# A change to a kernel

A Trainium2 kernel in raw Bass. Each change is traced through the code before it is run; then its result is given, and at the end why.

## The inputs

From the reference program:

~~~python
kernel_name = 'mk_decoder_preln_d2_seqx_r4_c517d3'
~~~

The reference program's inputs, by name, type and shape:

~~~text
x: float32 [16, 112, 256]
ctx_1024: float32 [16, 375, 256]
mask_Bx1x1xS2_bk0: bool [16, 1, 1, 375]
L0_attn_W_qkvf: float32 [1024, 256]
L0_attn_W_conv: float32 [16, 16, 4]
L0_attn_W_proj: float32 [256, 256]
L0_attn_W_ff1: float32 [256, 1024]
L0_attn_W_ff2: float32 [1024, 256]
L0_attn_ln1_g: float32 [256]
L0_attn_ln1_b: float32 [256]
L0_attn_ln2_g: float32 [256]
L0_attn_ln2_b: float32 [256]
L0_xattn_Wq: float32 [256, 256]
L0_xattn_bq: float32 [256]
L0_xattn_Wk: float32 [256, 256]
L0_xattn_bk: float32 [256]
L0_xattn_Wv: float32 [256, 256]
L0_xattn_bv: float32 [256]
L0_xattn_Wo: float32 [256, 256]
L0_xattn_bo: float32 [256]
L0_xattn_m_k: float32 [1, 64, 256]
L0_xattn_m_v: float32 [1, 64, 256]
L0_ffn_router_w: float32 [8, 256]
L0_ffn_w_fc: float32 [8, 1024, 256]
L0_ffn_w_proj: float32 [8, 256, 1024]
L0_ffn_shared_fc: float32 [1024, 256]
L0_ffn_shared_proj: float32 [256, 1024]
L1_attn_qkv_w: float32 [768, 256]
L1_attn_qkv_b: float32 [768]
L1_attn_out_w: float32 [256, 256]
L1_attn_out_b: float32 [256]
L1_attn_gate_w: float32 [256, 256]
L1_attn_gate_b: float32 [256]
L1_attn_pos_bias: float32 [40, 16]
L1_attn_scale_embed: float32 [40, 16]
L1_attn_if_gain: float32 [16]
L1_xattn_Wq: float32 [256, 256]
L1_xattn_bq: float32 [256]
L1_xattn_Wk: float32 [256, 256]
L1_xattn_bk: float32 [256]
L1_xattn_Wv: float32 [256, 256]
L1_xattn_bv: float32 [256]
L1_xattn_Wo: float32 [256, 256]
L1_xattn_bo: float32 [256]
L1_ffn_clip_x: float32 [1]
L1_ffn_clip_down: float32 [1]
L1_ffn_w_gate: float32 [704, 256]
L1_ffn_w_up: float32 [704, 256]
L1_ffn_w_down: float32 [256, 704]
~~~

## The kernel

This version passes the check below. Parts that the changes do not touch are left out, as marked.

~~~python
from contextlib import ExitStack
import numpy as np
import concourse.bass as bass
from concourse import mybir
F32 = mybir.dt.float32
BF16 = mybir.dt.bfloat16
U8 = mybir.dt.uint8
ALU = mybir.AluOpType
ACT = mybir.ActivationFunctionType
X = mybir.AxisListType.X
P = 128
NB, T, D = 16, 112, 256
# ... lines 13 to 15 left out
H, HD = 16, 16
HG = 4
NG = H // HG
# ... lines 19 to 25 left out
KC = 110
# ... lines 27 to 53 left out
    def after(self, step, k=0):
        return self.sem, step.times(self.per, AHEAD * self.per + k + 1)
# ... lines 56 to 60 left out
    def after(self, step):
        half = At(step.const // 2, [(r, c // 2) for r, c in step.regs])
        return self.sem(step), half.times(16 * self.per, 16 * self.per)
# ... lines 64 to 72 left out
def batch_steps(eng, step):
    step(At(0), mid=False, end=False)
    step(At(1), end=False)
# ... lines 76 to 78 left out
    step(At(NB), now=False)
    step(At(NB + 1), now=False, mid=False)
# ... lines 81 to 115 left out
def layer_norm(nc, stage, ns, psum, averager, src, dst, eps, gb=None):
# ... lines 117 to 186 left out
def perceptrons(nc, stage, psum, hT, accT, w_up, w_down, func, combine=None):
    nx = w_up.shape[0]
    gelu = func == ACT.Gelu
    with Scope(nc, stage) as s:
# ... lines 191 to 203 left out
        added = s.counter("added", 1)
# ... lines 205 to 214 left out
        def _(sp):
            def load(x, weighted):
# ... lines 217 to 222 left out
                if weighted:
                    if x.regs or x.const:
                        sp.wait_ge(*added.after(n - (GROUPS + 1)))
# ... lines 226 to 235 left out
        def _(pe):
            up_ready.start(pe)
            hidden_read.start(pe)
            def step(n, x, u, g, weighted):
# ... lines 240 to 246 left out
                pe.wait_ge(*(added if gelu else part_ready).after(n - 1))
# ... lines 248 to 268 left out
        @block.vector
        def _(dve):
            if not gelu:
                hidden_ready.start(dve)
                part_ready.start(dve)
            added.start(dve)
            def step(n, x, u, g, weighted):
                t = bass.ds(g * G, G)
                if not gelu:
                    for m in range(M8):
                        dve.wait_ge(*act_done.after(n, m))
                        dve.wait_ge(*hidden_read.after(n - 1, m))
                        nc.vector.tensor_tensor(hidden[:, m], relu[:, m % 2], relu[:, m % 2], ALU.mult).then_inc(hidden_ready.sem, 1)
                dve.wait_ge(*hidden_read.after(n, M8 - 1))
                dve.wait_ge(*added.after(n - 1))
                both = psum[:, 4:4 + C, 0:G]
                if gelu:
                    nc.vector.tensor_tensor(accT[:, :, t], accT[:, :, t], both, ALU.add).then_inc(added.sem, 1)
                    return
                if weighted:
                    dve.wait_ge(*weighed.after(x))
                    w = weight[:, u, t].unsqueeze(1).broadcast_to([P, C, G])
                    nc.vector.tensor_tensor(part[:], both, w, ALU.mult).then_inc(part_ready.sem, 1)
                    dve.wait_ge(*part_ready.after(n))
                    nc.vector.tensor_tensor(accT[:, :, t], accT[:, :, t], part[:], ALU.add).then_inc(added.sem, 1)
                else:
                    nc.vector.tensor_tensor(accT[:, :, t], accT[:, :, t], both, ALU.add).then_inc(part_ready.sem, 1)
                    dve.wait_ge(*part_ready.after(n))
                    dve.sem_inc(added.sem, 1)
            perceptron_steps(dve, step)
def add_into(nc, stage, dst, src):
    with Scope(nc, stage) as s:
        block = s.block()
        @block.vector
        def _(dve):
            nc.vector.tensor_tensor(dst[:], dst[:], src[:], ALU.add)
class Units:
    def __init__(self, s, units):
        self.all = units
        self.bank = {name: b for name, b, _ in units}
        self.reader = {name: eng for name, _, eng in units}
        self.made = s.counter("product_made", len(units))
        self.order = {name: k for k, (name, _, _) in enumerate(units)}
        self.read = {}
        for eng in ("act", "dve"):
            named = [name for name, _, e in units if e == eng]
            read = s.counter(f"product_read_by_{eng}", len(named)) if named else None
            self.read.update((name, (read, k)) for k, name in enumerate(named))
    def start_reads(self, eng, which):
        for sig in {sig for name, (sig, _) in self.read.items() if self.reader[name] == which}:
            sig.start(eng)
    def after_made(self, name, n):
        return self.made.after(n, self.order[name])
    def after_read(self, name, n):
        sig, k = self.read[name]
        return sig.after(n, k)
    def bank_before(self, name):
# ... lines 326 to 340 stand in the diff
    NS = 8 if memory else NG
    NT = H if memory else NG
    KEYS = NKEY if memory else T
# ... lines 344 to 350 stand in the diff
    with Scope(nc, stage) as s:
        hb = s.sb("hb", [P, 2, C, T])
        ctx = s.sb("ctx", [P, 2, C, NCTX]) if ctxT is not None else None
        qT = s.sb("qT", [P, 2, NG, T])
        kT = s.sb("kT", [P, 2, NG, NCTX + MEM if memory else T])
        v = s.sb("v", [P, 2, CHUNKS, H, 32])
        rowmax = s.sb("rowmax", [T, 2, H])
        negmax = s.sb("negmax", [T, 2, H]) if memory else None
        probs = s.sb("probs", [T, 2, H, KEYS])
        turned = s.sb("turned", [P, 4, 4, T])
        mixT = s.sb("mixT", [P, 2, NG * T])
        rden = s.sb("rden", [P, 2, NG * T])
        names = [x for x in w if x not in ("m_k", "m_v")]
        wt = {x: s.sb(x, list(w[x][1])) for x in names}
        if future:
            fT = s.sb("fT", [P, 2, C, T])
            qm = s.sb("qm", [T, 2, D])
            upT = s.sb("upT", [P, 2, C, FUT, T])
            vf = s.sb("vf", [T, 2, FUT, D])
            qk = s.sb("qk", [T, FUT, D])
            fscore = s.sb("fscore", [T, 2, FUT, H])
            fmax = s.sb("fmax", [T, 2, H])
            fprob = s.sb("fprob", [T, 2, FUT, H])
            weighted = s.sb("weighted", [T, FUT, D])
            fmix = s.sb("fmix", [T, 2, H, 32])
        if offset:
            factor = s.sb("factor", [T, 2, H, T])
            bias = s.sb("bias", [T, H, T])
        if memory:
            mk = s.sb("mk", [P, NG, MEM])
            mv = s.sb("mv", [MEM, H, HD])
            mvs = s.sb("mvs", [MEM, H, 32])
        units = Units(s, UNITS[kind])
        n_in = 1 + (ctxT is not None) + offset
        inputs = s.loads("inputs_loaded", n_in)
        factors = s.loads("factors_loaded", 1)
        scored = s.counter("scored", NS)
        maxed = s.counter("maxed", NS)
        shifted = s.counter("shifted", NS)
        probs_ready = s.counter("probs_ready", NS)
        tile_turned = s.counter("tile_turned", NT)
        turned_act = s.counter("turned_copied_by_act", NT // 2)
        turned_dve = s.counter("turned_copied_by_dve", NT // 2)
        mixed_in = s.counter("mixed_in", NT)
        dve_step = s.counter("dve_step", 6) if future else s.counter("scaled", NS) if offset else None
        biased = s.counter("biased", NS) if offset else None
        mix_copied = s.counter("mix_copied", 1)
        spread = s.counter("denominators_spread", 1)
        logged = s.counter("denominators_logged", 1)
        inverted = s.counter("denominators_inverted", 1)
        normed = s.counter("mix_normed", 1)
        gated = s.counter("mix_gated", 1) if offset else normed
        projected = s.counter("projected", 1)
        added = s.counter("added", 1)
        max_with_future = s.counter("max_with_future", NS) if future else None
        fexp = s.counter("future_exps", 1) if future else None
        ready = s.chain("ready")
        with nc.Block() as block:
            @block.sync
            def _(sp):
                for x in names:
                    ready.inc(sp.dma_start(wt[x][:], w[x][0]), 16)
                if offset:
                    ready.inc(sp.dma_start(bias[:], skewed["bias"]), 16)
                if memory:
# ... lines 416 to 419 left out
            def _(dve):
                nc.vector.memset(v[:], 1.0)
                if future:
                    nc.vector.memset(fmix[:], 1.0)
                if memory:
                    nc.vector.memset(probs[:, :, :, NKEY - 1:NKEY], 0.0)
                    nc.vector.memset(mvs[:], 1.0)
        if memory:
            with nc.Block() as block:
                @block.vector
                def _(dve):
                    for u in range(2):
                        nc.vector.tensor_scalar(kT[:, u, :, S2:S2 + MEM], mk[:], HD ** 0.5, None, ALU.mult)
                    nc.vector.tensor_scalar(mvs[:, :, 0:HD], mv[:], MEM ** 0.5, None, ALU.mult)
            with nc.Block() as block:
                @block.sync
                def _(sp):
                    first = S2 - 3 * KC
                    for u in range(2):
                        ready.inc(sp.dma_start(v[first:first + MEM, u, 3], mvs[:]), 16)
                    sp.wait_ge(ready.sem, ready.n)
        def slot_heads(j):
            return [2 * j, 2 * j + 1] if memory else [HG * c + j for c in range(NG)]
        def heads_view(ap, j):
            return ap[:, 2 * j:2 * j + 2] if memory else ap.rearrange("p (c j) -> p j c", j=HG)[:, j]
        def turn_tiles(i):
            if memory:
                return [(i, c) for c in range(4)]
            return [(HG * c + i, 0) for c in range(NG)]
        def last_slot(i):
            return i // 2 if memory else i
        block = s.block()
        @block.sync
        def _(sp):
            with sp.Fori(0, NB // 2) as i:
                for u in range(2):
                    n = At(u, [(i, 2)])
                    sp.wait_ge(*units.after_made(units.all[-1][0], n - 2))
                    sp.dma_start(hb[:, u], hT[:, :, tok(n)]).then_inc(inputs.sem(n), 16)
                    if ctxT is not None:
                        src = ctxT[bass.ds(n.times(1), 1)].rearrange("o (c p) s -> p (o c) s", p=P)[:, :, 0:NCTX]
                        sp.dma_start(ctx[:, u], src).then_inc(inputs.sem(n), 16)
                    if offset:
                        start = sp.snap(n.times(H * T * T, T - 1))
                        sp.wait_ge(*dve_step.after(n - 2, NS - 1))
                        src = bass.AP(skewed["dram"].tensor, start, [[T - 1, T], [T * T, H], [1, T]])
                        sp.dma_start(factor[:, u], src).then_inc(factors.sem(n), 16)
                        sp.dma_start(qT[:, u], qT_all[:, :, tok(n)]).then_inc(inputs.sem(n), 16)
        @block.tensor
        def _(pe):
            for x in (units.made, scored, tile_turned, mixed_in, spread, projected):
                x.start(pe)
            src_kv = ctx if ctxT is not None else hb
            def product(parts):
                for out, terms in parts:
                    for k, (a, b) in enumerate(terms):
                        mm = nc.tensor.matmul(out, a, b, start=k == 0, stop=k == len(terms) - 1)
                mm.then_inc(units.made.sem, 1)
            def front(n):
                u = n.parity
                pe.wait_ge(*inputs.after(n))
                for name, b, _ in units.all:
                    before = units.bank_before(name)
                    if before:
# ... lines 484 to 490 stand in the diff
                        product([(out[:, g * T:(g + 1) * T],
                                           [(wt["w" + name][:, c, g * P:(g + 1) * P], src[:, u, c, 0:T]) for c in range(C)])
                                          for g in range(NG)])
                    elif memory and name[0] == "k":
                        g = int(name[1])
                        product([(out[:, 0:S2], [(wt["wk"][:, c, g * P:(g + 1) * P], ctx[:, u, c, :]) for c in range(C)]
                                           + [(const["maskrow"][0:1, :], const["masked"][0:1, bass.ds(n.times(S2), S2)])])])
                    elif memory and name[0] == "v":
                        k0 = int(name[1]) * KC
                        rows = min(KC, S2 - k0)
                        product([(out[0:rows, 0:D], [(ctx[:, u, c, k0:k0 + rows], wt["wv"][:, c, :]) for c in range(C)])])
                    elif name == "v":
                        product([(out[0:T, 0:D], [(src_kv[:, u, c, 0:T], wt["wv"][:, c, :]) for c in range(C)])])
                    elif name == "f":
                        product([(out[:, m * T:(m + 1) * T],
                                           [(wt["wf"][:, c, m * P:(m + 1) * P], hb[:, u, c, :]) for c in range(C)]) for m in range(C)])
                    elif name == "qm":
                        product([(out[0:T, 0:D], [(hb[:, u, c, :], wt["wqm"][:, c, :]) for c in range(C)])])
                    elif name[:2] == "up":
                        m = int(name[2])
                        if m == 0:
                            pe.wait_ge(*units.after_read("f", n))
                        product([(out[:, f * T:(f + 1) * T], [(wt["conv"][:, f, :], fT[:, u, m, :])]) for f in range(FUT)])
                    else:
                        if name == "kf0":
                            pe.wait_ge(*units.after_read("up1", n))
                        half = int(name[2])
                        wx = wt["wkm" if name[0] == "k" else "wv"]
                        product([(out[0:T, f * D:(f + 1) * D],
                                           [(upT[:, u, c, 2 * half + f, :], wx[:, c, :]) for c in range(C)]) for f in range(2)])
            def scores(n, j):
                u = n.parity
                if j == 0:
                    for name in ("q", "k", "k3"):
                        if name in units.reader:
                            pe.wait_ge(*units.after_read(name, n))
                if memory:
                    pe.wait_ge(*probs_ready.after(n if j >= 2 else n - 1, (j - 2) % NS))
                    for b, h in enumerate(slot_heads(j)):
                        r = 32 * (h % HG)
                        mm = nc.tensor.matmul(psum[0:T, 2 * (j % 2) + b, 0:S2 + MEM], qT[r:r + 32, u, h // HG, :], kT[r:r + 32, u, h // HG, :], start=True, stop=True)
                else:
                    pe.wait_ge(*(dve_step if offset else shifted).after(n - 1, j))
                    if not offset:
                        nc.tensor.matmul(psum[0:T, j, 0:G], identb[0:T, 0:T], maskb[:], start=True, stop=False, skip_group_check=True)
                    for c, h in enumerate(slot_heads(j)):
                        r = 32 * j
# ... lines 538 to 558 stand in the diff
                        for g in range(NG):
                            nc.tensor.matmul(psum[:, 7, g * T:(g + 1) * T], fmix[:, u, HG * g:HG * (g + 1)].rearrange("p h e -> p (h e)"),
                                             ident[0:T, 0:T], start=g == 0, stop=False, skip_group_check=True)
                wait_for = turned_act if i % 2 == 0 else turned_dve
                pe.wait_ge(*wait_for.after(n, i // 2))
                for k, (h, c) in enumerate(turn_tiles(i)):
                    g, r = h // HG, 32 * (h % HG)
                    mm = nc.tensor.matmul(psum[r:r + 32, 7, g * T:(g + 1) * T], v[0:KR, u, c, h, :], turned[0:KR, i % 4, k, :],
                                          start=c == 0 and not future, stop=c == CHUNKS - 1, skip_group_check=future)
                mm.then_inc(mixed_in.sem, 1)
            def spread_denominators(n, last):
                pe.wait_ge(*units.after_read(units.last_in(6), At(NB - 1) if last else n + 2))
                pe.wait_ge(*added.after(n - 1))
                pe.wait_ge(*mix_copied.after(n))
                nc.tensor.matmul(psum[:, 6, 0:NG * T], const["spreader"][:], mixT[:, n.parity], start=True, stop=True).then_inc(spread.sem, 1)
            def output(n):
                pe.wait_ge(*gated.after(n))
                pe.wait_ge(*inverted.after(n))
                for m in range(C):
                    for g in range(NG):
                        mm = nc.tensor.matmul(psum[:, 6, m * T:(m + 1) * T], wt["wo"][:, g, m * P:(m + 1) * P], mixT[:, n.parity, g * T:(g + 1) * T],
                                              start=g == 0, stop=g == NG - 1)
                mm.then_inc(projected.sem, 1)
            def step(n, now=True, mid=True, end=True):
# ... lines 583 to 602 stand in the diff
            units.start_reads(act, "act")
            for x in [probs_ready, turned_act, mix_copied, logged, inverted] + ([fexp] if future else []):
                x.start(act)
            nc.scalar.preload_act_table_set("natural_log_exp_and_others")
            def read(name, n, out, in_, **how):
                act.wait_ge(*units.after_made(name, n))
                nc.scalar.activation(out, in_, ACT.Identity if "bias" in how else ACT.Copy, **how).then_inc(units.read[name][0].sem, 1)
            def front(n):
                u = n.parity
                for name, b, eng in units.all:
                    if eng != "act":
                        continue
                    if memory:
                        if name == "k0":
                            act.wait_ge(*scored.after(n - 2, NS - 1))
                        g = int(name[1])
                        read(name, n, kT[:, u, g, 0:S2], psum[:, b, 0:S2], bias=wt["bk"][:, g:g + 1])
                        continue
                    if name == "q":
                        act.wait_ge(*scored.after(n - 2, NS - 1))
                        read(name, n, qT[:, u], psum[:, b, 0:G].rearrange("p (g t) -> p g t", g=NG), scale=HD ** -0.5)
                    elif name == "k":
                        read(name, n, kT[:, u], psum[:, b, 0:G].rearrange("p (g t) -> p g t", g=NG))
                    elif name == "f":
                        act.wait_ge(*units.after_made("vf1", n - 2))
                        read(name, n, fT[:, u], psum[:, b, 0:C * T].rearrange("p (c t) -> p c t", c=C))
                    elif name == "v":
                        act.wait_ge(*mixed_in.after(n - 2, NT - 1))
                        read(name, n, v[0:T, u, 0, :, 0:HD], psum[0:T, b, 0:D].rearrange("p (h d) -> p h d", h=H))
                    elif name == "qm":
                        act.wait_ge(*units.after_read("kf1", n - 2))
                        read(name, n, qm[:, u], psum[0:T, b, 0:D])
                    elif name[:2] == "up":
                        read(name, n, upT[:, u, int(name[2])], psum[:, b, 0:G].rearrange("p (f t) -> p f t", f=FUT))
                    else:
                        if name == "vf0":
                            act.wait_ge(*dve_step.after(n - 2, 4))
                        k = int(name[2])
                        read(name, n, vf[:, u, 2 * k:2 * k + 2], psum[0:T, b, :].rearrange("p (f d) -> p f d", f=2))
            def exps(n, j):
                u = n.parity
                if memory:
                    act.wait_ge(*shifted.after(n, j))
                    act.wait_ge(*tile_turned.after(n - 2, 2 * j + 1))
                    for b, h in enumerate(slot_heads(j)):
                        e = nc.scalar.activation(probs[:, u, h, 0:S2 + MEM], psum[0:T, 2 * (j % 2) + b, 0:S2 + MEM], ACT.Exp, bias=negmax[:, u, h:h + 1], scale=scale)
                else:
                    act.wait_ge(*shifted.after(n, j))
                    x = probs[:, u, j * NG:(j + 1) * NG, :]
                    e = nc.scalar.activation(x, x, ACT.Exp, scale=scale)
                e.then_inc(probs_ready.sem, 1)
            def copy_turned(n, i):
                act.wait_ge(*tile_turned.after(n, i))
                act.wait_ge(*mixed_in.after(n if i >= 4 else n - 1, (i - 4) % NT))
                nc.scalar.copy(turned[0:KR, i % 4], psum[0:KR, 4 + i % 2, 0:G].rearrange("p (k t) -> p k t", k=4)).then_inc(turned_act.sem, 1)
            def invert(n):
                u = n.parity
                act.wait_ge(*spread.after(n))
                act.wait_ge(*normed.after(n - 2))
                nc.scalar.activation(rden[:, u], psum[:, 6, 0:NG * T], ACT.Ln).then_inc(logged.sem, 1)
                act.wait_ge(*logged.after(n))
                nc.scalar.activation(rden[:, u], rden[:, u], ACT.Exp, scale=-1.0).then_inc(inverted.sem, 1)
            def step(n, now=True, mid=True, end=True):
                if now:
                    front(n)
                for j in range(NS):
                    if mid:
# ... lines 670 to 679 stand in the diff
                    nc.scalar.activation(fprob[:, n.parity], fscore[:, n.parity], ACT.Exp).then_inc(fexp.sem, 1)
                if mid:
                    act.wait_ge(*mixed_in.after(n - 1, NT - 1))
                    act.wait_ge(*projected.after(n - 3))
                    nc.scalar.copy(mixT[:, (n - 1).parity], psum[:, 7, 0:NG * T]).then_inc(mix_copied.sem, 1)
            batch_steps(act, step)
        @block.vector
        def _(dve):
            units.start_reads(dve, "dve")
            for x in [maxed, shifted, turned_dve, added] + ([dve_step, max_with_future] if future else []) + ([dve_step, biased] if offset else []):
                x.start(dve)
            def read(name, n, out, in_, other, op=ALU.add):
                dve.wait_ge(*units.after_made(name, n))
                nc.vector.tensor_tensor(out, in_, other, op).then_inc(units.read[name][0].sem, 1)
            def front(n):
                u = n.parity
                for name, b, eng in units.all:
                    if eng != "dve":
                        continue
                    if name in ("q", "k"):
                        dve.wait_ge(*scored.after(n - 2, NS - 1))
                        dst = qT if name == "q" else kT
                        bb = wt["b" + name][:].unsqueeze(2).broadcast_to([P, NG, T])
                        read(name, n, dst[:, u], psum[:, b, 0:G].rearrange("p (g t) -> p g t", g=NG), bb)
                    elif name[0] == "v":
                        dve.wait_ge(*mixed_in.after(n - 2, NT - 1))
                        c = int(name[1]) if memory else 0
                        rows = min(KC, S2 - c * KC) if memory else T
                        read(name, n, v[0:rows, u, c, :, 0:HD], psum[0:rows, b, 0:D].rearrange("p (h d) -> p h d", h=H),
                             wt["bv"][0:rows, :].rearrange("p (h d) -> p h d", h=H))
                    else:
                        if name == "kf0":
                            dve.wait_ge(*units.after_read("qm", n))
                            dve.wait_ge(*dve_step.after(n - 1, 0))
                        k = int(name[2])
                        read(name, n, qk[:, 2 * k:2 * k + 2], psum[0:T, b, :].rearrange("p (f d) -> p f d", f=2),
                             qm[:, u].unsqueeze(1).broadcast_to([T, 2, D]), ALU.mult)
                if future:
                    dve.wait_ge(*units.after_read("kf1", n))
                    dve.wait_ge(*dve_step.after(n - 2, 2))
                    dve.wait_ge(*fexp.after(n - 2))
                    nc.vector.tensor_reduce(fscore[:, u], qk[:].rearrange("p f (h d) -> p f h d", d=HD), X, ALU.add).then_inc(dve_step.sem, 1)
                    dve.wait_ge(*dve_step.after(n, 0))
                    dve.wait_ge(*max_with_future.after(n - 2, NS - 1))
                    nc.vector.tensor_reduce(fmax[:, u], fscore[:, u].rearrange("p f h -> p h f"), X, ALU.max).then_inc(dve_step.sem, 1)
            def shift(n, j):
                u = n.parity
                dve.wait_ge(*scored.after(n, j))
                mx = heads_view(rowmax[:, u], j)
                if memory:
                    nc.vector.tensor_reduce(mx, psum[0:T, 2 * (j % 2):2 * (j % 2) + 2, 0:S2 + MEM], X, ALU.max).then_inc(maxed.sem, 1)
                    dve.wait_ge(*maxed.after(n, j))
                    dve.wait_ge(*probs_ready.after(n - 2, j))
                    nc.vector.tensor_scalar(heads_view(negmax[:, u], j), mx, -scale, None, ALU.mult).then_inc(shifted.sem, 1)
                    return
                x = probs[:, u, j * NG:(j + 1) * NG, :]
                src = psum[0:T, j, 0:G].rearrange("p (c s) -> p c s", c=NG)
                dve.wait_ge(*tile_turned.after(n - 2, j))
                if offset:
                    f = factor[:, u].rearrange("p (c j) s -> p j c s", j=HG)[:, j]
                    bj = bias[:].rearrange("p (c j) s -> p j c s", j=HG)[:, j]
                    if j == 0:
                        dve.wait_ge(*factors.after(n))
                    nc.vector.scalar_tensor_tensor(x, f, 1.0, src, ALU.add, ALU.mult).then_inc(dve_step.sem, 1)
                    dve.wait_ge(*dve_step.after(n, j))
                    nc.vector.scalar_tensor_tensor(x, x, HD ** -0.5, bj, ALU.mult, ALU.add).then_inc(biased.sem, 1)
                    dve.wait_ge(*biased.after(n, j))
                    src = x
                nc.vector.tensor_reduce(mx, src, X, ALU.max).then_inc(maxed.sem, 1)
                dve.wait_ge(*maxed.after(n, j))
                if future:
                    dve.wait_ge(*dve_step.after(n, 1))
                    nc.vector.tensor_tensor(mx, mx, heads_view(fmax[:, u], j), ALU.max).then_inc(max_with_future.sem, 1)
                    dve.wait_ge(*max_with_future.after(n, j))
                nc.vector.tensor_tensor(x, src, mx.unsqueeze(2).broadcast_to([T, NG, T]), ALU.subtract).then_inc(shifted.sem, 1)
            def copy_turned(n, i):
                dve.wait_ge(*tile_turned.after(n, i))
                dve.wait_ge(*mixed_in.after(n if i >= 4 else n - 1, (i - 4) % NT))
                nc.vector.tensor_copy(turned[0:KR, i % 4], psum[0:KR, 4 + i % 2, 0:G].rearrange("p (k t) -> p k t", k=4)).then_inc(turned_dve.sem, 1)
            def future_centered(n):
                u = n.parity
                dve.wait_ge(*max_with_future.after(n, NS - 1))
                nc.vector.tensor_tensor(fscore[:, u], fscore[:, u], rowmax[:, u].unsqueeze(1).broadcast_to([T, FUT, H]), ALU.subtract).then_inc(dve_step.sem, 1)
            def future_mix(n):
                u = n.parity
                dve.wait_ge(*fexp.after(n))
                dve.wait_ge(*units.after_read("vf1", n))
                dve.wait_ge(*dve_step.after(n - 1, 5))
                dve.wait_ge(*mixed_in.after(n - 2, 0))
                nc.vector.tensor_reduce(fmix[:, u, :, HD:HD + 1].rearrange("p h e -> p (h e)"), fprob[:, u].rearrange("p f h -> p h f"), X, ALU.add).then_inc(dve_step.sem, 1)
                w4 = weighted[:].rearrange("p f (h d) -> p (f h) d", d=HD)
                v4 = vf[:, u].rearrange("p f (h d) -> p (f h) d", d=HD)
                p4 = fprob[:, u].rearrange("p f h -> p (f h)").unsqueeze(2).broadcast_to([T, FUT * H, HD])
                nc.vector.tensor_tensor(w4, v4, p4, ALU.mult).then_inc(dve_step.sem, 1)
                dve.wait_ge(*dve_step.after(n, 4))
                nc.vector.tensor_reduce(fmix[:, u, :, 0:HD], weighted[:].rearrange("p f (h d) -> p h d f", d=HD), X, ALU.add).then_inc(dve_step.sem, 1)
            def add_output(n):
                dve.wait_ge(*projected.after(n))
                out = psum[:, 6, 0:C * T].rearrange("p (c t) -> p c t", c=C)
                if future:
                    nc.vector.tensor_tensor(accT[:, :, tok(n)], accT[:, :, tok(n)], out, ALU.add).then_inc(added.sem, 1)
                    return
                for c in range(C):
                    a = nc.vector.scalar_tensor_tensor(accT[:, c, tok(n)], out[:, c], wt["bo"][:, c:c + 1], accT[:, c, tok(n)], ALU.add, ALU.add)
                a.then_inc(added.sem, 1)
            def step(n, now=True, mid=True, end=True):
# ... lines 786 to 799 stand in the diff
                    future_mix(n)
            batch_steps(dve, step)
        @block.gpsimd
        def _(pool):
            normed.start(pool)
            if offset:
                gated.start(pool)
            def normalise(n):
                u = n.parity
                pool.wait_ge(*inverted.after(n))
                nc.gpsimd.tensor_tensor(mixT[:, u], mixT[:, u], rden[:, u], ALU.mult).then_inc(normed.sem, 1)
                if offset:
                    pool.wait_ge(*normed.after(n))
                    m = mixT[:, u].rearrange("p (g t) -> p g t", g=NG)
                    nc.gpsimd.tensor_tensor(m, m, gateT[:, :, tok(n)], ALU.mult).then_inc(gated.sem, 1)
            with pool.Fori(0, NB // 2) as i:
                for u in range(2):
                    normalise(At(u, [(i, 2)]))
def offset_factors(nc, psum, w, hT, qT_all, gateT, skewed):
    with Scope(nc, "prep") as s:
        names = ("wq", "bq", "gate_w", "gate_b", "gain", "rel")
        wt = {x: s.sb(x, list(w[x][1])) for x in names}
        loaded = s.chain("weights_loaded")
        with nc.Block() as block:
            @block.sync
            def _(sp):
                for x in names:
                    loaded.inc(sp.dma_start(wt[x][:], w[x][0]), 16)
                sp.wait_ge(loaded.sem, loaded.n)
        made = s.counter("made", 2 * NG)
        q_read = s.counter("queries_read", NG)
        gate_read = s.counter("gates_read", NG)
        gained = s.counter("gained", NG)
        with nc.Block() as block:
            @block.tensor
            def _(pe):
                made.start(pe)
                with pe.Fori(0, GROUPS) as g:
                    n, t = At(0, [(g, 1)]), bass.ds(g * G, G)
                    for k in range(2 * NG):
                        if k < NG:
                            pe.wait_ge(*q_read.after(n - 1, k))
                            lhs = wt["wq"][:, :, k * P:(k + 1) * P]
                        else:
                            pe.wait_ge(*gate_read.after(n - 1, k - NG))
                            lhs = wt["gate_w"][:, :, (k - NG) * P:(k - NG + 1) * P]
                        for c in range(C):
                            mm = nc.tensor.matmul(psum[:, k, 0:G], lhs[:, c], hT[:, c, t], start=c == 0, stop=c == C - 1)
                        mm.then_inc(made.sem, 1)
            @block.scalar
            def _(act):
                gate_read.start(act)
                nc.scalar.preload_act_table(ACT.Sigmoid)
                with act.Fori(0, GROUPS) as g:
                    n, t = At(0, [(g, 1)]), bass.ds(g * G, G)
                    for k in range(NG):
                        act.wait_ge(*made.after(n, NG + k))
# ... lines 857 to 882 left out
        def bank(u, j):
# ... lines 884 to 899 left out
        def _(pe):
            product.start(pe)
            for pair in batches(pe):
                for n in pair:
                    u = n.parity
                    pe.wait_ge(*queries.after(n))
                    for j in range(NG):
                        pe.wait_ge(*(odd if j % 2 else even).after(n - 2, j // 2))
                        r = slice(32 * j, 32 * j + 32)
                        for c in range(NG):
                            mm = nc.tensor.matmul(bank(u, j)[:, c * T:(c + 1) * T], qb[r, u, c, :], wt["rel"][r, :], start=True, stop=True)
# ... lines 911 to 915 left out
        def _(act):
            even.start(act)
            for pair in batches(act):
                for n in pair:
                    wait_stored(act, n)
                    for j in (0, 2):
                        act.wait_ge(*product.after(n, j))
                        nc.scalar.copy(head_rows(n.parity, j), bank(n.parity, j).rearrange("p (c s) -> p c s", c=NG)).then_inc(even.sem, 1)
        @block.vector
        def _(dve):
            odd.start(dve)
            for pair in batches(dve):
                for n in pair:
                    wait_stored(dve, n)
                    for j in (1, 3):
                        dve.wait_ge(*product.after(n, j))
                        nc.vector.tensor_copy(head_rows(n.parity, j), bank(n.parity, j).rearrange("p (c s) -> p c s", c=NG)).then_inc(odd.sem, 1)
# ... lines 933 to 999 left out
def quantised(nc, psum, const, w, hT, accT):
# ... lines 1001 to 1004 left out
    with Scope(nc, "quant") as s:
# ... lines 1006 to 1023 left out
        both = s.sb("both", [P, 2 * NT_])
# ... lines 1025 to 1051 left out
        with nc.Block() as block:
            @block.vector
            def _(dve):
# ... lines 1055 to 1058 left out
                for rows, a, col, _ in pieces():
                    last = nc.vector.tensor_reduce(wmax[0:rows, col:col + 1], a, X, ALU.max, apply_absolute_value=True)
                link(last)
# ... lines 1062 to 1173 left out
        added = s.counter("added", 1)
# ... lines 1175 to 1183 left out
        def _(dve):
            clipped.start(dve)
            rounded.start(dve)
            added.start(dve)
            with dve.Fori(0, GROUPS) as g:
# ... lines 1189 to 1199 left out
                a.then_inc(added.sem, 1)
        @block.tensor
        def _(pe):
            down_used.start(pe)
            with pe.Fori(0, GROUPS) as g:
                n = At(0, [(g, 1)])
                pe.wait_ge(*added.after(n - 1))
# ... lines 1207 to 1211 left out
def decoder(nc, a, out, stages=6):
    with ExitStack() as stack:
        def sb(name, shape, dt=F32):
            return stack.enter_context(nc.sbuf_tensor(name, shape, dt))
        psum = stack.enter_context(nc.psum_tensor("psum", [P, 8, 512], F32))
# ... lines 1217 to 1235 left out
        with nc.Block() as block:
            @block.sync
            def _(sp):
                for dst, src in ((xT[:], a["xT"].rearrange("(c p) t -> p c t", p=P)), (ident[:], a["ident"]), (spreader[:], a["spreader"]), (maskf[:], a["causal"]),
# ... lines 1240 to 1266 left out
        with nc.sbuf_tensor("yT", [P, C, TOK], F32) as yT:
            layer_norm(nc, "n0", ns, psum, averager, xT, yT, eps)
            layer_norm(nc, "n1", ns, psum, averager, yT, hT, eps, ln1)
            attention(nc, "a0", "future", psum, const,
# ... lines 1271 to 1275 left out
        if stages > 1:
            layer_norm(nc, "n3", ns, psum, averager, xT, hT, eps)
            attention(nc, "x0", "memory", psum, const,
# ... lines 1279 to 1286 left out
        if stages > 3:
            layer_norm(nc, "n5", ns, psum, averager, xT, hT, eps)
            with nc.sbuf_tensor("qT_all", [P, NG, TOK], F32) as qT_all, nc.sbuf_tensor("gateT", [P, NG, TOK], F32) as gateT:
# ... lines 1290 to 1293 left out
                attention(nc, "a1", "offset", psum, const,
# ... lines 1295 to 1297 left out
        if stages > 4:
            layer_norm(nc, "n6", ns, psum, averager, xT, hT, eps)
            attention(nc, "x1", "causal", psum, const,
# ... lines 1301 to 1322 left out
def laid_out(i):
# ... lines 1324 to 1330 left out
    f["causal"] = np.where(np.arange(T)[None, :] <= np.arange(T)[:, None], 0.0, NEG).astype(np.float32)
# ... lines 1332 to 1382 left out
~~~

## The check

Each version is built for the chip and then run in the instruction-level simulator with its race detector on. The run must end, and the outputs must be finite and agree with the reference within bounds. A version can fail by a data race, a semaphore race, a deadlock, NaN or inf, wrong values, a read of memory that it has not written, or a refusal by the build. The simulator fills memory that was never written with NaN and refuses most reads of bytes that still belong to an earlier tile. The race detector takes semaphore waits and drains, with what follows from them, as order. Queue order serves between TensorE's matmuls and transposes, except in the row-tile case below; on another engine it does not order a compute instruction's write after an earlier compute instruction's read, whatever the distance. It also counts as data races, when nothing orders them, two engines on one PSUM bank and 32-partition quadrant, reads included; two matmuls from different row tiles of one tiling mode into one bank and quadrant; and two Pool instructions in which different Q7 cores both read or both write the same 16 partitions, the cores being counted from each operand's start partition. A wait on an engine's compute instruction covers its earlier compute instructions. Most reads of SBUF or PSUM bytes last written under another tensor's name are refused, padding included.

## Change 1, to the kernel above

~~~diff
--- before.py
+++ after.py
@@ -326,15 +326,15 @@
         before = [u for u, b, _ in self.all[:self.order[name]] if b == self.bank[name]]
         return before[-1] if before else None
     def last_in(self, bank):
-        return [u for u, b, _ in self.all if b == bank][-1]
+        return ([None] + [u for u, b, _ in self.all if b == bank])[-1]
 UNITS = {
-    "future": [("q", 6, "act"), ("k", 7, "act"), ("f", 6, "act"), ("v", 7, "act"), ("qm", 6, "act"),
-               ("up0", 7, "act"), ("up1", 6, "act"), ("kf0", 7, "dve"), ("kf1", 6, "dve"),
-               ("vf0", 7, "act"), ("vf1", 6, "act")],
-    "memory": [("q", 6, "dve")] + [(f"k{g}", 7 - g % 2, "act") for g in range(NG)]
-              + [(f"v{g}", 7 - g % 2, "dve") for g in range(4)],
-    "offset": [("k", 6, "dve"), ("v", 7, "dve")],
-    "causal": [("q", 6, "dve"), ("k", 7, "dve"), ("v", 6, "dve")],
+    "future": [("q", 6, "act"), ("f", 4, "act"), ("k", 5, "act"), ("qm", 6, "act"), ("up0", 4, "act"),
+               ("up1", 5, "act"), ("v", 6, "act"), ("kf0", 4, "dve"), ("kf1", 5, "dve"),
+               ("vf0", 6, "act"), ("vf1", 4, "act")],
+    "memory": [("q", 6, "dve"), ("k0", 4, "act"), ("k1", 5, "act"), ("k2", 6, "act"), ("k3", 4, "act"),
+               ("v0", 5, "dve"), ("v1", 6, "dve"), ("v2", 4, "dve"), ("v3", 5, "dve")],
+    "offset": [("k", 6, "dve"), ("v", 4, "dve")],
+    "causal": [("q", 6, "dve"), ("k", 4, "dve"), ("v", 5, "dve")],
 }
 def attention(nc, stage, kind, psum, const, w, hT, accT, ctxT=None, qT_all=None, gateT=None, skewed=None):
     memory, future, offset = kind == "memory", kind == "future", kind == "offset"
@@ -344,7 +344,6 @@
     KR = KC if memory else T
     CHUNKS = NKEY // KC if memory else 1
     NCTX = S2 if memory else T
-    SPREAD_SLOT = 1
     OUT_SLOT = NS - 1 if not memory else 4
     scale = 1.0 if future or offset else HD ** -0.5
     ident, identb, maskb = const["ident"], const["identb"], const["maskb"]
@@ -484,7 +483,7 @@
                         pe.wait_ge(*units.after_read(before, n))
                     else:
                         pe.wait_ge(*units.after_read(units.last_in(b), n - 1))
-                        pe.wait_ge(*(mix_copied.after(n - 2) if b == 7 else added.after(n - 3)))
+                        pe.wait_ge(*(added.after(n - 3) if b == 6 else (turned_act if b == 4 else turned_dve).after(n - 2, NT // 2 - 1)))
                     out = psum[:, b]
                     if name in ("q", "k") and not (name == "k" and memory):
                         src = hb if name == "q" else src_kv
@@ -538,21 +537,22 @@
                         mm = nc.tensor.matmul(psum[0:T, j, c * T:(c + 1) * T], qT[r:r + 32, u, c, :], kT[r:r + 32, u, c, :],
                                               start=offset, stop=True, skip_group_check=not offset)
                 mm.then_inc(scored.sem, 1)
-            def turn(n, i):
+            def turn(n, i, last):
                 u = n.parity
+                if i < 2 and not last and units.last_in(4 + i):
+                    pe.wait_ge(*units.after_read(units.last_in(4 + i), n + 1))
                 pe.wait_ge(*probs_ready.after(n, last_slot(i)))
                 pe.wait_ge(*(turned_act if i % 2 == 0 else turned_dve).after(n if i >= 2 else n - 1, ((i - 2) % NT) // 2))
                 for k, (h, c) in enumerate(turn_tiles(i)):
                     col = h if memory else i * NG + k
                     mm = nc.tensor.transpose(psum[0:KR, 4 + i % 2, k * T:(k + 1) * T], probs[:, u, col, c * KR:(c + 1) * KR], ident[0:T, 0:T])
                 mm.then_inc(tile_turned.sem, 1)
-            def mix(n, i, last):
+            def mix(n, i):
                 u = n.parity
                 if i == 0:
                     for name in ("v", "v3"):
                         if name in units.reader:
                             pe.wait_ge(*units.after_read(name, n))
-                    pe.wait_ge(*units.after_read(units.last_in(7), n if last else n + 1))
                     pe.wait_ge(*mix_copied.after(n - 1))
                     if future:
                         pe.wait_ge(*dve_step.after(n, 5))
@@ -583,20 +583,20 @@
                 if now:
                     front(n)
                 for j in range(NS):
-                    if end and j == SPREAD_SLOT:
+                    if now:
+                        scores(n, j)
+                    if end and j == 0:
                         spread_denominators(n - 2, not now)
                     if end and j == OUT_SLOT:
                         output(n - 2)
                     if mid:
                         for i in range(j * NT // NS, (j + 1) * NT // NS):
-                            turn(n - 1, i)
+                            turn(n - 1, i, not now)
                             if i >= 2:
-                                mix(n - 1, i - 2, not now)
-                    if now:
-                        scores(n, j)
+                                mix(n - 1, i - 2)
                 if mid:
-                    mix(n - 1, NT - 2, not now)
-                    mix(n - 1, NT - 1, not now)
+                    mix(n - 1, NT - 2)
+                    mix(n - 1, NT - 1)
             batch_steps(pe, step)
         @block.scalar
         def _(act):
@@ -670,10 +670,10 @@
                         for i in range(j * NT // NS, (j + 1) * NT // NS):
                             if i % 2 == 0:
                                 copy_turned(n - 1, i)
-                    if end and j == SPREAD_SLOT:
-                        invert(n - 2)
                     if now:
                         exps(n, j)
+                    if end and j == 0:
+                        invert(n - 2)
                 if now and future:
                     act.wait_ge(*dve_step.after(n, 2))
                     act.wait_ge(*dve_step.after(n - 2, 4))
@@ -786,14 +786,14 @@
                 if now:
                     front(n)
                 for j in range(NS):
+                    if now:
+                        shift(n, j)
                     if mid:
                         for i in range(j * NT // NS, (j + 1) * NT // NS):
                             if i % 2:
                                 copy_turned(n - 1, i)
                     if end and j == OUT_SLOT:
                         add_output(n - 2)
-                    if now:
-                        shift(n, j)
                 if now and future:
                     future_centered(n)
                 if now and future:
~~~

### Trace

1. Hunks in order.
- `last_in` returns `None` for a bank without units.
- `UNITS` moves products from banks 6/7 to 4/5/6 and reorders them.
- `SPREAD_SLOT` goes.
- In PE `front`, the first product of bank 4 or 5 waits on `turned_act` or `turned_dve` of n-2; bank 6 keeps `added.after(n - 3)`.
- `turn` gains `last` and waits for a bank's last unit read; `mix` loses its wait on `last_in(7)`.
- PE `step` puts `scores` first and the spread at slot 0.
- ACT `step` puts `invert` after `exps` at slot 0.
- DVE `step` puts `shift` before `copy_turned`.

2. Bank map. Scores use 0 to 3, transposes `4 + i % 2`, spread and output 6, mixing 7. Bank 7 now has one writer group (`mix`) and one reader, the ACT copy with `mix_copied`. Is the removed `mix` wait needed? It guarded unit reads of bank 7, and no unit lives there. `pe.wait_ge(*mix_copied.after(n - 1))` remains for i == 0. Closed.

3. Banks 4 and 5, transposes to products. Front(n) is issued after PE step n-1, whose last transposes are turn(n-2, ..). For bank 4 the last copy is `turned_act.after(n - 2, NT // 2 - 1)`: index 1 for NT=4, 7 for NT=16. Even tiles go to bank 4 and to ACT, odd tiles to bank 5 and to DVE, so the selection `turned_act if b == 4` matches. A wait covers the engine's earlier copies. At n=0 the wait names step -2, which the start value allows, since waits at n-3 stand in the same code and both counters are started on their engines.

4. Products to transposes. In step n, turn(n-1, 0) waits `after_read(units.last_in(4 + i), n + 1)` with its n being n-1, hence the reads of batch n.
- future: bank 4 ends with vf1 (ACT), bank 5 with kf1 (DVE).
- memory: v2 and v3.
- causal: k and v.
- offset: v in bank 4; bank 5 gives `None` and the `and` skips it.

Tiles i >= 2 follow in PE program order. At n=NB `last` is true; no front(NB) exists, and reads of batch NB-1 were already waited for in step NB-1. No bank collision remains here, across engines either: a later reader always follows a PE write that waited for the former one.

5. Inside a front, does every reuse wait? `bank_before` gives the previous unit of that bank. Future: f(4) then up0 waits f; k(5) then up1 waits k; q, qm, v, vf0 in bank 6 chain; kf0 waits up0 and up1; kf1 waits up1; vf1 waits kf0's DVE read. Memory: k3 waits k0, v0 waits k1, k2 waits q, v1 waits k2, v2 waits k3, v3 waits v0. Read counters index in list order per engine, and the engine loops read in that same order.

6. Does the new order cycle? Future ACT reads q, f, k, qm, up0, up1, v, vf0, vf1. PE needs k before up1, qm before v, v before vf0: all earlier in ACT's list. DVE kf0 waits `after_read("qm", n)`, earlier on ACT than up0. Memory ACT reads only k0..k3 and DVE q, v0..v3; v0 needs k1, v1 needs k2, with no reverse edge past k2's need of q, which is DVE's first. No loop.

7. SBUF reuse under the new unit order. fT and upT of batch n: ACT waits `after_made("vf1", n - 2)` at f, before up0; vf1 is still the last product, so it covers kf, up and vf reads. kT is covered by the `scored` wait at q. v waits `mixed_in.after(n - 2, NT - 1)`. The hb reload waits on `units.all[-1]`, still vf1, v3 or v, which PE makes last.

8. Deadlock over the middle trip, NS=4, n=5. PE: front(5), scores(5,0), spread(3), turn(4,0), scores(5,1), turn(4,1), scores(5,2), turn(4,2), mix(4,0), scores(5,3), output(3), turn(4,3), mix(4,1), mix(4,2), mix(4,3). ACT slot 0: copy(4,0), exps(5,0), invert(3). DVE: shift(5,0), shift(5,1), copy(4,1), shift(5,2), shift(5,3), copy(4,3), add_output(3). scores(5,j) need shift or dve_step of batch 4. turn(4,2) needs copy(4,0), ACT's first. output(3) needs invert(3), whose spread came at slot 0, then Pool. DVE copy(4,3) needs turn(4,3), after output on PE, but output needs no DVE work of slot 3. add_output then follows. The tail is also free: fexp(5) waits future_centered(5), and ACT's `mixed_in.after(n - 1, NT - 1)` wait comes after fexp.

9. Memory, NS=8, NT=16. Slot j: scores(n,j), turns 2j and 2j+1, mixes 2j-2 and 2j-1. scores(n,j) waits `probs_ready` j-2; ACT issues copy(2j-4) then exps(n,j-2), and turn 2j-4 was issued in PE slot j-2. turn 2j waits ACT copy 2j-2, behind exps(n,j-2) only, which needs shift(n,j-2); DVE reaches that after copy 2j-5, whose turn is in slot j-3. mix 2j-1 needs DVE copy 2j-1 from slot j-1. copy 2j+1 needs mix 2j-3, from PE slot j-1. For j=0 and 1 the waits fall on batch n-1. OUT_SLOT 4 falls after invert at 0. Nothing waits forward.

10. Bank 6 with the spread moved to slot 0. Spread(n-2) waits the bank's last unit read of batch n, `added.after(n - 1)` (batch n-3) and `mix_copied`. Output waits `inverted`, so Ln has read. Front(n+1) waits `added` of n-2. At n=NB, `At(NB - 1)` is used; at NB+1 spread(NB-1) waits added(NB-2), given by DVE in step NB. The order holds.

11. Does moving `shift` up open a DVE write after an earlier read? rowmax[u] of n overwrites what batch n-2 read. `scored.after(n, j)` leads through scores(n,j)'s wait to shifted(n-1,j), or dve_step(n-1,j) for offset, which covers earlier DVE work including future_centered(n-2). In memory it leads through probs_ready (j-2 of n, or of n-1) to shifted. probs of n-2 are covered by `tile_turned.after(n - 2, j)`, and in memory by the wait in `exps`. turned slots still wait on `mixed_in`. These hold without the old position.

12. Operands: no new instruction, only bank numbers change; every product fits one bank (G=448, 512 for kf/vf). First matmuls of products keep start, and the transposes overwrite, so stale accumulate bits in banks 4/5 do not add; the Trainium skill states that a first_mm matmul clears its bank's bits and overwrites. Different row tiles do not newly meet: scores keep banks 0 to 3. `SPREAD_SLOT` has no use in the printed after-code.

13. Weighing. No fault was met. The riskiest access is the transpose into banks 4/5 after products of the next batch; `pe.wait_ge(*units.after_read(units.last_in(4 + i), n + 1))` closes it, and the `turned_*` wait in `front` closes the reverse. Lines 76 to 78 and the counter's AHEAD are left out, and are taken as unchanged. The forecast is a pass.

Verdict before the run: it passes the check (chance of passing: 88 in 100).

### Result

The version passed the check.

## Why change 1 passed

A near version failed with a data race:

~~~text
PsumBankConflict: PSUM bank conflict (core 0): PE WRITE(psum) and the earlier Activation READ(psum) both use PSUM bank 6, partitions 0-31, and nothing orders them: the earlier instruction is Activation instruction #40 and engine PE is only synchronized with Activation instructions through #39.
Prior Instruction I-1273 : ACT Activation wait:S[a0_product_made]>=54 out=[dt.float32@a0_vf_set:[[2048, 112], [1, 512]]] in=[dt.float32@psum_set+3072:[[4096, 112], [1, 512]], 0, 1, 0] func=ActivationFunctionType.Copy  update:S[a0_product_read_by_act]++1
[cut]
~~~

From that version to this one:

~~~diff
--- before.py
+++ after.py
@@ -483,4 +483,5 @@
                         pe.wait_ge(*units.after_read(before, n))
                     else:
+                        pe.wait_ge(*units.after_read(units.last_in(b), n - 1))
                         pe.wait_ge(*(added.after(n - 3) if b == 6 else (turned_act if b == 4 else turned_dve).after(n - 2, NT // 2 - 1)))
                     out = psum[:, b]
~~~

The weak point is the first product of a bank in PE `front`, in the early batches. In the new table bank 6 of "future" ends with `("vf0", 6, "act")`, and the next batch starts with `("q", 6, "act")`. In steady state `spread_denominators` already waits for the bank's last read of the newest batch. Steps 0 and 1 run with `end=False`, so no spread is issued there. The wait `added.after(n - 3)` concerns an older batch.

What is left is `pe.wait_ge(*units.after_read(units.last_in(b), n - 1))`, which the near version lacked. Its message names an ACT read of bank 6 (`psum_set+3072` is 6 × 512 floats) into `a0_vf_set`, with PE synchronized through #39 and the read at #40. That fits: vf0's product waits for the read of `v`, which stands just before vf0 in ACT's list, and in step 0 nothing on PE waits for the read of vf0 itself. The PE write is not named; it is likely the next batch's `q`. The count 54 fits vf0 as tenth of eleven units (44 + 10), likely batch 0.

The rule, from the check and the message, is that two engines on one bank and 32-partition quadrant need an order. The Trainium skill's PSUM page says such an overlap raises `PSUM_COLLISION`.

On a chip. No chip run of this version is shown, and a pass in the simulator leaves that open.

The trace in hindsight. The forecast was right, but the trace never quoted the deciding wait. Steps 3 and 4 order transposes against products, step 5 stays "Inside a front", and step 10 orders bank 6 through the spread, which is absent in steps 0 and 1. Step 13's "riskiest access" is another one.

Step 7, "kT is covered by the `scored` wait at q": in "memory" ACT takes that wait at `k0`, and in "offset" DVE takes it at `k`.

Step 9, "behind exps(n,j-2) only": at j=2, copy 2 also follows `invert(n - 2)` on ACT. That is harmless, since its spread is issued in PE slot 0.

Step 13 rested on `AHEAD` and part of `batch_steps`, which are left out; the pass settles that in the simulator.

To carry over. When a change reassigns units to PSUM banks in a pipelined loop, check that each bank's first write of a batch waits for the bank's last unit read of the previous batch, above all in the first steps, where later stages that would supply that order do not run.
